# A change to a kernel

A Trainium2 kernel in raw Bass. Each change is traced through the code before it is run; then its result is given, and at the end why.

## The inputs

From the reference program:

~~~python
kernel_name = 'mk_adaln_d1_jaxref_r8_ad3f20'
_drawn_inputs = setup_inputs
def setup_inputs(seed: int=0):
    np.random.seed(seed)
    _w = jnp.asarray
    def _L0_attn_setup():
        import jax, jax.numpy as jnp
        import numpy as np
        NUM_HEADS = 16
        LN_EPS = 1e-05
        key = jax.random.key(seed)
        ks = jax.random.split(key, 5)
        B, S, E = (4, 128, 128)
        x = jax.random.normal(ks[0], (B, S, E), dtype=jnp.float32)
        Wq = jax.random.normal(ks[1], (E, E), dtype=jnp.float32) * E ** (-0.5)
        Wk = jax.random.normal(ks[2], (E, E), dtype=jnp.float32) * E ** (-0.5)
        Wv = jax.random.normal(ks[3], (E, E), dtype=jnp.float32) * E ** (-0.5)
        Wo = jax.random.normal(ks[4], (E, E), dtype=jnp.float32) * E ** (-0.5)
        gamma = jnp.ones((E,), dtype=jnp.float32)
        beta = jnp.zeros((E,), dtype=jnp.float32)
        return {'x': x, 'Wq': Wq, 'Wk': Wk, 'Wv': Wv, 'Wo': Wo, 'gamma': gamma, 'beta': beta}
    _L0_attn_in = _L0_attn_setup()
    def _L0_ffn_setup():
        import jax, jax.numpy as jnp
        import numpy as np
        E, K = (8, 2)
        key = jax.random.key(seed)
        ks = jax.random.split(key, 5)
        B, S, H, I = (2, 128, 128, 512)
        scale_h = 1.0 / np.sqrt(H)
        scale_i = 1.0 / np.sqrt(I)
        return {'hidden_states': jax.random.normal(ks[0], (B, S, H), jnp.float32), 'conf_w': jax.random.normal(ks[1], (E, H), jnp.float32) * 0.1 * scale_h, 'conf_b': jnp.zeros((E,), jnp.float32), 'gate_w': jax.random.normal(ks[2], (E, I, H), jnp.float32) * scale_h, 'up_w': jax.random.normal(ks[3], (E, I, H), jnp.float32) * scale_h, 'down_w': jax.random.normal(ks[4], (E, H, I), jnp.float32) * scale_i, 'wealth': jnp.ones((E,), jnp.float32)}
    _L0_ffn_in = _L0_ffn_setup()
    _L0_c = _w((lambda *s: np.random.randn(*s).astype(np.float32) * 0.05)(8, 128))
    _L0_wmod = _w((lambda *s: np.random.randn(*s).astype(np.float32) * 0.05)(128, 6 * 128) * 128 ** (-0.5))
    _d = {'L0_attn_x': _L0_attn_in['x'], 'L0_attn_Wq': _L0_attn_in['Wq'], 'L0_attn_Wk': _L0_attn_in['Wk'], 'L0_attn_Wv': _L0_attn_in['Wv'], 'L0_attn_Wo': _L0_attn_in['Wo'], 'L0_attn_gamma': _L0_attn_in['gamma'], 'L0_attn_beta': _L0_attn_in['beta'], 'L0_ffn_conf_w': _L0_ffn_in['conf_w'], 'L0_ffn_conf_b': _L0_ffn_in['conf_b'], 'L0_ffn_gate_w': _L0_ffn_in['gate_w'], 'L0_ffn_up_w': _L0_ffn_in['up_w'], 'L0_ffn_down_w': _L0_ffn_in['down_w'], 'L0_ffn_wealth': _L0_ffn_in['wealth'], 'L0_c': _L0_c, 'L0_wmod': _L0_wmod}
    _x0 = _d['L0_attn_x']
    _d['L0_attn_x'] = jax.random.normal(jax.random.fold_in(jax.random.key(seed), 1), (8, 512, 128), dtype=_x0.dtype)
    del _x0
    return _d
def setup_inputs(seed=0):
    import zlib
    import numpy as np
    out = dict(_drawn_inputs(seed))
    spreads = {'L0_attn_gamma': (1.0, 0.2),
     'L0_attn_beta': (0.0, 0.33),
     'L0_ffn_conf_b': (0.0, 0.1),
     'L0_ffn_wealth': (1.0, 0.2)}
    factors = {}
    for name, (base, spread) in spreads.items():
        noise = np.random.default_rng([zlib.crc32(name.encode()), seed]).standard_normal(out[name].shape)
        drawn = base * np.exp(spread * noise) if base else spread * noise
        out[name] = jnp.asarray(drawn.astype(out[name].dtype))
    for name, factor in factors.items():
        out[name] = (out[name] * factor).astype(out[name].dtype)
    return out
~~~

## The kernel

This version passes the check below. Parts that the changes do not touch are left out, as marked.

~~~python
from contextlib import ExitStack
import concourse.bass as bass
from concourse import mybir
ALU = mybir.AluOpType
ACT = mybir.ActivationFunctionType
AX = mybir.AxisListType
F32 = mybir.dt.float32
BF16 = mybir.dt.bfloat16
I32 = mybir.dt.int32
P = 128
B = 8
S = 512
E = 128
# ... lines 14 to 16 left out
G = 4
J = H // G
NT = B * TB
PARTS = 3
MPARTS = 2
KROWS = D * PARTS * PARTS
KALL = MPARTS + KROWS
TRIO = 3
KMASK = KALL + -(-P // TRIO)
SPAN = 50
FAINT = -24
PAT = 64
# ... lines 29 to 34 left out
NBANKS, TBANKS = 4, 2
# ... lines 36 to 74 left out
def adaln_attention_moe(nc, x, cT, wmod, wqT, wkT, wvT, woT, gamma, beta,
                        confT, conf_b, wealth, gateT, upT, downT, out):
    qd = nc.dram_tensor("q_parts_dram", [B * E, PARTS, PARTS, S], BF16, kind="Internal").ap()
    kd = nc.dram_tensor("k_parts_dram", [B * E, PARTS, PARTS, S], BF16, kind="Internal").ap()
    xd = nc.dram_tensor("dispatched", [XROWS, ROW], F32, kind="Internal").ap()
    yd = nc.dram_tensor("expert_out", [YROWS, E], F32, kind="Internal").ap()
    with ExitStack() as ctx:
        def sb(name, shape, dt=F32):
            return ctx.enter_context(nc.sbuf_tensor(name, shape, dt))
# ... lines 84 to 88 left out
        psT = ctx.enter_context(nc.psum_tensor("psT", [P, TBANKS, 512], F32))
        psO = ctx.enter_context(nc.psum_tensor("psO", [P, 512], F32))
        psM = ctx.enter_context(nc.psum_tensor("psM", [P, 512], F32))
# ... lines 92 to 99 left out
        qparts = sb("qparts", [P, PARTS, S], BF16)
        kparts = sb("kparts", [P, PARTS, S], BF16)
        qres = sb("qres", [P, S])
        kres = sb("kres", [P, S])
        hT = sb("hT", [P, S])
        xn = sb("xn", [P, TB, E])
        oT = sb("oT", [P, S])
        on = sb("on", [P, TB, E])
# ... lines 108 to 127 left out
        zero_b = sb("zero_b", [P, P], BF16)
        qpat = sb("qpat", [P, P], BF16)
        kpat = sb("kpat", [P, P], BF16)
# ... lines 131 to 133 left out
        csil = sb("csil", [P, B])
        modT = sb("modT", [P, 2, B])
        mod8 = sb("mod8", [B, 4, E])
        modbc = sb("modbc", [P, B, 4, E])
        wq = sb("wq", [P, E])
        wk = sb("wk", [P, E])
# ... lines 140 to 164 left out
        bids, masked_b, t2, t3, first, second, both = (
            sb(n, [P, TB, NX]) for n in ("bids", "masked_b", "t2", "t3", "first", "second", "both"))
# ... lines 167 to 172 left out
        base = sb("base", [P, NX])
# ... lines 174 to 218 left out
        zeroed, ident_ready, vaug_set = sem("zeroed"), sem("ident_ready"), sem("vaug_set")
        pat_chain, pat_ready, qpat_set, kpat_set, ones_set, ones_in = (
            sem("pat_chain"), sem("pat_ready"), sem("qpat_set"), sem("kpat_set"), sem("ones_set"), sem("ones_in"))
        c_exp, c_silu, c_chain = sem("c_exp"), sem("c_silu"), sem("c_chain")
        modT_full, modT_ready, mod8_full, mod8_chain, mod8_ready = (
            sem("modT_full"), sem("modT_ready"), sem("mod8_full"), sem("mod8_chain"), sem("mod8_ready"))
        bc_full, bc_ready = sem("bc_full"), sem("bc_ready")
        st_chain, rs_chain, rs_ready, xn_ready = sem("st_chain"), sem("rs_chain"), sem("rs_ready"), sem("xn_ready")
        sx_chain, sx_ready = sem("sx_chain"), sem("sx_ready")
        xT_full, hT_ready = sem("xT_full"), sem("hT_ready")
        q_full, q_hi, q_r1, q_mid, q_parts = sem("q_full"), sem("q_hi"), sem("q_r1"), sem("q_mid"), sem("q_parts")
        k_full, k_hi, k_r1, k_mid, k_parts = sem("k_full"), sem("k_hi"), sem("k_r1"), sem("k_mid"), sem("k_parts")
        v_full, v_tmp, v_ready = sem("v_full"), sem("v_tmp"), sem("v_ready")
        qk_out = sem("qk_out")
        st_in = [sem(f"stack_in{g}") for g in range(G)]
        nat_full, nat_done = sem("nat_full"), sem("nat_done")
        m_chain, m_parts, mT_full, m_row = sem("m_chain"), sem("m_parts"), sem("mT_full"), sem("m_row")
        m_in = [sem(f"m_in{g}") for g in range(G)]
# ... lines 237 to 243 left out
        banks = [psN[:, i] for i in range(NBANKS)] + [psT[:, i] for i in range(TBANKS)]
        psG, psU, psX = banks[0:2], banks[2:4], banks[5][:, 0:P]
        psY = psO[:, 0:E]
        psF = banks[0:4]
        abs8, clamp8, sign8 = (probs[0:B, 1, i * 4 * E:(i + 1) * 4 * E].rearrange("p (i e) -> p i e", i=4)
                               for i in range(3))
        wm = probs[:, 0, 0:6 * E]
# ... lines 251 to 266 left out
        sg, hh = ([carve(space_p, FF) for _ in range(2)] for _ in range(2))
        ew = [carve(space_w, 2, FF) for _ in range(2)]
        xgT = [carve(space_p, P) for _ in range(2)]
        over_thr = passed_by[:, 0:NX * NT].rearrange("p (e i) -> p e i", e=NX)
        xg = [carve(space_k, ROW) for _ in range(U)]
        ysb = [carve(space_k, E) for _ in range(U)]
        padrows = carve(space_q, 2 * NX, ROW)
# ... lines 274 to 279 stand in the diff
              for b in range(B)]
        def slots_of(b):
            return slots_last if isinstance(b, int) and b == B - 1 else slots
        passed = {e: sem(f"passed_{e}") for e in ("sp", "pe", "dve", "pool")}
        def hold(name, eng, s, value):
            eng.wait_ge(s, value)
            if not isinstance(value, int):
                eng.sem_inc(passed[name], 1)
        def step_at(b, g, n):
            return b + (g + n) // G, (g + n) % G
        def has_earlier(b):
            return not (isinstance(b, int) and b == 0)
        def there(b, g, n):
            return not isinstance(b, int) or 0 <= G * b + g + n < STEPS
        def has_batch(b):
            return not isinstance(b, int) or 0 <= b < B
        EARLY = 4
        LATER = {0: 4, 1: 5, 2: 6, 4: 7}
        def all_steps(step):
            for s in range(STEPS):
                step(s // G, s % G)
# ... lines 301 to 309 left out
        def _(sp):
# ... lines 311 to 314 left out
            sp.dma_start(wm, wmod).then_inc(wm_in, 16)
            for dst, src in ((wq, wqT), (wk, wkT), (wv, wvT), (wo, woT)):
                sp.dma_start(dst[:], src).then_inc(w_in, 16)
# ... lines 318 to 322 left out
            sp.dma_start(wealth_bc[:], wealth.broadcast_to([P, NX])).then_inc(fc_in, 16)
            for b in range(2, B):
                x_load(b)
            def parts_out(b, parts, ready, dst):
                hold("sp", sp, ready, b + 1)
                for i in range(PARTS):
                    sp.dma_start(dst(bass.ds(b * E, E), i), parts[:]).then_inc(qk_out, 16)
            def q_out(b):
# ... lines 331 to 339 stand in the diff
            def max_rows(b, g):
                hold("sp", sp, m_row, 4 * b + g + 1)
                for a in range(MPARTS):
                    sp.dma_start(qst[g][a:a + 1].rearrange("p j (n t) -> p (j n) t", t=P),
                                 mrow[a * J * TB:(a + 1) * J * TB, :]).then_inc(m_in[g], 16)
            def step(b, g):
                if there(b, g, -1) and there(b, g, 3):
                    if g == 1:
                        hold("sp", sp, qk_out, 96 * (b + 2))
                    hold("sp", sp, t_full, UNITS * (4 * b + g))
                    stacks_in(*step_at(b, g, 3))
                if there(b, g, 1):
                    max_rows(*step_at(b, g, 1))
                if g == 0 and has_batch(b + 1):
                    q_out(b + 1)
                    k_out(b + 1)
                if isinstance(b, int) and 1 <= G * b + g <= 6:
                    for i in (2 * (G * b + g - 1), 2 * (G * b + g - 1) + 1):
                        dst, src = ((gu_w[:, :, 0], gateT), (gu_w[:, :, 1], upT), (down_w, downT))[i // 4]
                        e = slice(i % 4 * (NX // 4), (i % 4 + 1) * (NX // 4))
                        sp.dma_start(dst[:, e], src[:, e]).then_inc(ew_in, 16)
            sp.wait_ge(ones_set, 1)
# ... lines 362 to 374 stand in the diff
                j = U * i + u
                if not (isinstance(i, int) and i == 0):
                    hold("sp", sp, xgT_full, j - U + 1)
                    hold("sp", sp, dsc_chain, 5 * (j - U + 1))
# ... lines 379 to 410 left out
        def _(pe):
            bank = [None]
            def take(free=None):
                if bank[0] is not None:
                    pe.wait_ge(*bank[0])
                bank[0] = free
# ... lines 417 to 429 left out
            def scores(b, g, u):
# ... lines 431 to 433 left out
                if not (isinstance(b, int) and UNITS * (4 * b + g) + u < ago):
                    pe.wait_ge(exp_done, UNITS * (4 * b + g) + u + 1 - ago)
                for col, j, blk in exp_blocks(u):
                    if blk < TB - 1:
                        pe.matmul(psT[:, u % TBANKS, col + P:col + S - P * blk], kst[g][0:KALL, j, blk * P:(blk + 1) * P],
                                  qst[g][0:KALL, j, (blk + 1) * P:S], start=True, stop=True)
                    mm = pe.matmul(psT[:, u % TBANKS, col:col + P], kst[g][0:KMASK, j, blk * P:(blk + 1) * P],
                                   qst[g][0:KMASK, j, blk * P:(blk + 1) * P], start=True, stop=True)
                mm.then_inc(t_full, 1)
            def values(b, g, c):
                if c == 0:
                    if g == 0:
                        pe.wait_ge(v_ready, b + 1)
                    if not (isinstance(b, int) and b == 0 and g == 0):
                        pe.wait_ge(oT_ready, 4 * b + g)
                blk = CHUNKS[c]
                base, stride, units = probs_block(blk)
                pe.wait_ge(exp_done, UNITS * (4 * b + g) + units)
                w = S - P * blk
                for j in range(J):
                    o = base + stride * j
                    mm = pe.matmul(psO[32 * j:32 * j + 32, blk * P:S], vaug[:, blk, g * J + j, :],
                                   probs[:, g % 2, o:o + w], start=(c == 0), stop=(c == TB - 1))
                mm.then_inc(pv_done, 1)
            def turn_values(b, g):
                take((og_done, 4 * b + g + 1))
                pe.wait_ge(oT_ready, 4 * b + g + 1)
                for n in range(TB):
                    mm = pe.transpose(psM[:, n * P:(n + 1) * P], oT[:, n * P:(n + 1) * P], identf[:])
                mm.then_inc(og_full, 1)
            def turn_max(b, g):
                take((m_row, 4 * b + g + 1))
                hold("pe", pe, m_parts, 4 * b + g + 1)
                pe.transpose(psM[:].bitcast(BF16)[0:MPARTS * J * TB, 0:P], mparts[:].rearrange("p a j n -> p (a j n)"),
                             identb[:]).then_inc(mT_full, 1)
            def turn_x(b):
                take((hT_ready, b + 1))
                pe.wait_ge(xn_ready, b + 1)
                for n in range(TB):
                    mm = pe.transpose(psM[:, n * P:(n + 1) * P], xn[:, n, :], identf[:])
                mm.then_inc(xT_full, 1)
            def project_q(b):
# ... lines 476 to 483 stand in the diff
                    mm = pe.matmul(psM[:, n * P:(n + 1) * P], hT[:, n * P:(n + 1) * P], wv[:], start=True, stop=True)
                mm.then_inc(v_full, 1)
            def turn_attn(b):
                take((lnT_ready, b + 1))
                pe.wait_ge(onn_ready, b + 1)
                for n in range(TB):
                    mm = pe.transpose(psM[:, n * P:(n + 1) * P], onn[:, n, :], identf[:])
                mm.then_inc(lnT_full, 1)
            def project_o(b):
                take((proj_ready, b + 1))
                for n in range(TB):
                    mm = pe.matmul(psM[:, n * P:(n + 1) * P], lnT[:, n * P:(n + 1) * P], wo[:], start=True, stop=True)
                mm.then_inc(wo_full, 1)
            def spread(b, bank):
                pe.matmul(bank, rowsel[:, b, :], mod8[:].rearrange("p i e -> p (i e)"),
                          start=True, stop=True).then_inc(bc_full, 1)
            def turn_h(b):
                if h_bank(b) is psM:
                    take((h2T_ready, b + 1))
                pe.wait_ge(h2_ready, b + 1)
                for n in range(TB):
                    mm = pe.transpose(h_bank(b)[:, n * P:(n + 1) * P], rows_of(b)[:, n, 0:E], identf[:])
                mm.then_inc(h2T_full, 1)
            def experts(b):
                if h_bank(b) is psM:
                    take((z_ready, b + 1))
                else:
                    pe.wait_ge(h2T_ready, b + 1)
                pe.matmul(h_bank(b)[:, 0:TB * NX], onesrow[:], confb[:].unsqueeze(1).broadcast_to([1, TB, NX]),
# ... lines 513 to 517 left out
            def rank(b):
                if h_bank(b) is psM:
                    take((r_chain, LINKS * b + 21))
# ... lines 521 to 526 left out
            def count_head():
                take((head_counted, 1))
                pe.wait_ge(taken_chain, 5 * FULL_B + 1)
                pe.matmul(psM[:, 0:NX], ones[:], taken[:, TB], start=True, stop=True).then_inc(count_full, 1)
            def count_all():
                take()
                pe.wait_ge(taken_chain, 5 * B + 1)
                pe.matmul(psM[:, 0:NX], ones[:], taken[:, TB], start=True, stop=True).then_inc(count_full, 1)
            def step(b, g):
                for k in range(NAT):
# ... lines 537 to 552 left out
                    if isinstance(b, int) and k == 9 and 4 * b + g in LATER:
                        take((bc_ready, LATER[4 * b + g] + 1))
                        spread(LATER[4 * b + g], psM[:])
# ... lines 556 to 568 left out
                        if g == 1 and k == 6:
                            project_v(b + 1)
                    if has_batch(b - 1):
                        if g == 2 and k == 7:
# ... lines 573 to 586 stand in the diff
            pe.wait_ge(hT_ready, 1)
            project_q(0)
# ... lines 589 to 594 stand in the diff
                spread(b, psT[:, b % TBANKS])
            pe.wait_ge(ones_in, 16)
            for k in range(NAT):
                nat(0, 0, k)
# ... lines 599 to 630 left out
            def turn_in(i, u):
                j, par = U * i + u, u % 2
                pe.wait_ge(xg_in[u], 16 * (i + 1))
                if not (isinstance(i, int) and j == 0):
                    pe.wait_ge(xgT_ready, j)
                pe.transpose(psX, xg[u][:, 0:E], identf[:]).then_inc(xgT_full, 1)
            def gate_up(i, u):
# ... lines 638 to 642 left out
                for half, bank, full in ((0, psG, g_full), (1, psU, u_full)):
# ... lines 644 to 646 left out
                    mm.then_inc(full, 1)
# ... lines 648 to 680 left out
        def _(act):
            act.wait_ge(c_in, 16)
            nc.scalar.activation(cse[:], cs[:], ACT.Exp, scale=-1.0).then_inc(c_exp, 1)
            def q_pattern(g):
                nc.scalar.activation(qst[g][PAT:P].rearrange("p j (n t) -> p (j n) t", t=P),
                                     qpat[PAT:P].unsqueeze(1).broadcast_to([P - PAT, J * TB, P]), ACT.Copy
# ... lines 687 to 697 left out
            def x_norm(b, tiles):
                if 0 in tiles:
                    if isinstance(b, int) and b == 2:
# ... lines 701 to 714 left out
                                                bias=shiftO[:, n:n + 1])
                if TB - 1 in tiles:
                    last.then_inc(onn_ready, 1)
            def shift_in(b):
# ... lines 719 to 729 stand in the diff
                    act.wait_ge(v_ready, b)
                nc.scalar.activation(vtmp[:].rearrange("p n h d -> p (n h d)"), psM[:], ACT.Copy).then_inc(v_tmp, 1)
            def place_v(b):
                act.wait_ge(v_tmp, b + 1)
                if isinstance(b, int) and b == 0:
# ... lines 735 to 737 left out
                nc.scalar.activation(vaug[:, :, :, 0:D], vtmp[:], ACT.Copy).then_inc(v_ready, 1)
            def keep_max(b, g):
                act.wait_ge(mT_full, 4 * b + g + 1)
                s = 4 * b + g
                if not (isinstance(b, int) and s == 0):
                    pb, pg = (b, g - 1) if g else (b - 1, G - 1)
                    act.wait_ge(m_in[pg], 16 * MPARTS * (pb + 1))
                nc.scalar.activation(mrow[:], psM[:].bitcast(BF16)[0:MPARTS * J * TB, 0:P], ACT.Copy).then_inc(m_row, 1)
            def exps(b, g, u):
                act.wait_ge(t_full, UNITS * (4 * b + g) + u + 1)
                if u == 0 and not (isinstance(b, int) and 4 * b + g < 2):
                    act.wait_ge(pv_done, 16 * b + 4 * g - 4)
                nc.scalar.activation(probs[:, g % 2, 512 * u:512 * (u + 1)], psT[:, u % TBANKS, :], ACT.Exp,
                                     scale=SOFTMAX_SCALE).then_inc(exp_done, 1)
            def keep_values(b, g):
                act.wait_ge(pv_done, 16 * b + 4 * g + 4)
                if not (isinstance(b, int) and 4 * b + g < 1):
                    act.wait_ge(og_full, 4 * b + g)
                nc.scalar.activation(oT[:], psO[:], ACT.Copy).then_inc(oT_ready, 1)
            def keep_attn(b):
                act.wait_ge(lnT_full, b + 1)
                nc.scalar.activation(lnT[:], psM[:], ACT.Identity, scale=gam[:, 0:1], bias=bet[:, 0:1]
                                     ).then_inc(lnT_ready, 1)
            def keep_spread(b, bank):
                act.wait_ge(bc_full, b + 1)
                nc.scalar.activation(modbc[:, b].rearrange("p i e -> p (i e)"), bank, ACT.Copy).then_inc(bc_ready, 1)
            def keep_h(b):
# ... lines 765 to 767 left out
                nc.scalar.activation(h2T[:], h_bank(b)[:], ACT.Copy).then_inc(h2T_ready, 1)
            def keep_z(b):
                act.wait_ge(z_full, b + 1)
                if has_earlier(b):
                    act.wait_ge(r_chain, LINKS * (b - 1) + 1 if isinstance(b, int) else LINKS * b)
# ... lines 773 to 777 left out
            def step(b, g):
                for k in range(NAT):
                    if g == 0 and k == 0 and has_batch(b + 1) and not (isinstance(b, int) and b == 0):
                        high(b + 1, q_full, qparts, q_hi)
# ... lines 782 to 785 left out
                    if isinstance(b, int) and k == 9 and 4 * b + g in LATER:
                        keep_spread(LATER[4 * b + g], psM[:])
# ... lines 788 to 806 left out
                    if has_batch(b + 1):
                        if g == 0 and k == 5:
                            high(b + 1, k_full, kparts, k_hi)
# ... lines 810 to 813 left out
                    if g == 3 and k in (1, 2, 3, 5) and has_batch(b + 2):
                        x_norm(b + 2, ((1, 2, 3, 5).index(k),))
            act.wait_ge(pat_ready, 1)
            for g in range(2):
                q_pattern(g)
# ... lines 819 to 825 stand in the diff
            place_v(0)
            for b in range(EARLY):
                keep_spread(b, psT[:, b % TBANKS])
            keep_max(0, 0)
            shift_in(1)
            high(1, q_full, qparts, q_hi)
# ... lines 832 to 852 left out
            def keep_weights(i, u):
                j, par = U * i + u, u % 2
                e = act.value_load(tile_w_i[0:1, bass.ds(j, 1)], min_val=0, max_val=NX - 1)
                if not (isinstance(i, int) and j < 2):
                    act.wait_ge(u_full, j - 1)
                nc.scalar.activation(ew[par][:].rearrange("p k f -> p (k f)"),
                                     gu_w[:, bass.ds(e, 1)].rearrange("p o k f -> p (o k f)"), ACT.Copy).then_inc(ew_ready, 1)
            def silu(i, u):
                j, par = U * i + u, u % 2
                act.wait_ge(g_full, j + 1)
                if not (isinstance(i, int) and j < 2):
# ... lines 864 to 894 left out
        def _(dve):
            V = nc.vector
            def k_pattern(g):
                V.tensor_copy(kst[g][PAT:P].rearrange("p j (n t) -> p (j n) t", t=P),
                              kpat[PAT:P].unsqueeze(1).broadcast_to([P - PAT, J * TB, P])).then_inc(kpat_set, 1)
# ... lines 900 to 904 left out
            nc.vector.tensor_tensor(csil[:], cs[:], cse[:], ALU.mult).then_inc(c_silu, 1)
# ... lines 906 to 908 left out
            def mean_var(s6, m2, chain, b, used):
                if used is not None and has_earlier(b):
# ... lines 911 to 914 left out
            def norm(src, m2, rs, dst, done, tiles):
                for n in tiles:
                    last = V.tensor_scalar(dst[:, n, :], src[:, n, :], m2(n), rs(n), ALU.subtract, ALU.mult)
                if TB - 1 in tiles:
                    last.then_inc(done, 1)
# ... lines 920 to 930 left out
            def max_high(b, g):
                s = 4 * b + g
                hold("dve", dve, nat_done, NAT * (4 * b + g + 1))
                if not (isinstance(b, int) and s == 0):
                    hold("dve", dve, mT_full, s)
                nc.vector.tensor_reduce(mparts[:, 0], negm[:, g % 2].unsqueeze(3), axis=AX.X, op=ALU.max).then_inc(m_chain, 1)
            def max_low(b, g):
                hold("dve", dve, m_chain, 4 * b + g + 1)
                nc.vector.tensor_tensor(mparts[:, 1], negm[:, g % 2], mparts[:, 0], ALU.subtract).then_inc(m_parts, 1)
# ... lines 940 to 950 stand in the diff
                    hold("dve", dve, m_parts, 4 * b + g - 1)
                blocks = nat_blocks(k)
                w = blocks[0][3]
                dst = negm[:, g % 2, blocks[0][1]:blocks[-1][1] + 1, blocks[0][2]]
                src = psN[:, k % NBANKS, 0:w * len(blocks)].rearrange("p (h s) -> p h s", s=w)
                nc.vector.tensor_reduce(dst, src, axis=AX.X, op=ALU.max, negate=True).then_inc(nat_done, 1)
            def normalise(b, g):
                dve.wait_ge(og_full, 4 * b + g + 1)
                v = psM[:].rearrange("p (n j c) -> p n j c", n=TB, j=J)
# ... lines 960 to 963 left out
                nc.vector.tensor_tensor(on[:, :, g * J * D:(g + 1) * J * D].rearrange("p n (j d) -> p n j d", j=J),
                                        v[:, :, :, 0:D], rec[:].unsqueeze(3).broadcast_to([P, TB, J, D]),
                                        ALU.mult).then_inc(og_done, 1)
            def gate_out(b):
                dve.wait_ge(wo_full, b + 1)
                if not (isinstance(b, int) and b == 0):
                    dve.wait_ge(x1_ready, b)
                nc.vector.tensor_tensor(proj[:], psM[:].rearrange("p (n e) -> p n e", n=TB),
                                        modbc[:, b, 0:1, :].broadcast_to([P, TB, E]), ALU.mult).then_inc(proj_ready, 1)
# ... lines 973 to 975 left out
            def over(ap, shape):
                return ap.unsqueeze(2).broadcast_to(shape)
            grid = [P, TB, NX]
            def route(b, i):
                def done(n):
# ... lines 981 to 987 left out
                if i == 1:
                    done(1)
                    last(V.reciprocal(t3[:], t2[:]))
                if i == 2:
                    done(2)
                    last(V.tensor_tensor(bids[:], t3[:], wealth_bc[:].unsqueeze(1).broadcast_to(grid), ALU.mult))
# ... lines 994 to 1049 left out
            def step(b, g):
                for k in range(NAT):
# ... lines 1052 to 1109 left out
                    if (b, g, k) == (B - 1, 0, 7):
                        dve.wait_ge(count_full, 1)
                        V.tensor_tensor(counts[:], psM[:, 0:NX], full_base[:], ALU.subtract).then_inc(head_counted, 1)
# ... lines 1113 to 1118 left out
                    if (b, g, k) == (B - 1, 2, 9):
                        table(slice(0, N1), nfull, None)
                        V.nop().then_inc(tiles_ready, 1)
# ... lines 1122 to 1132 left out
            def tiles_of(n):
                link(V.tensor_tensor(over_thr, over(counts[:], [P, NX, NT]), thr[:].unsqueeze(1).broadcast_to([P, NX, NT]),
# ... lines 1135 to 1142 left out
            def head_shares():
                own = nhead[:, 0:NX]
                link(V.tensor_tensor(own, nfull[:], cums[1][:, 4:], ALU.subtract))
                link(V.tensor_scalar(own, own, float(N1), 0.0, ALU.add, ALU.max))
                link(V.tensor_tensor(own, own, nfull[:], ALU.min))
            def table(js, n, first):
# ... lines 1149 to 1152 left out
                link(V.tensor_tensor(v, over(jv[:, 0:w], wide), cums[1][:, 4:].unsqueeze(1).broadcast_to(wide), ALU.is_ge))
                link(V.tensor_reduce(tile_e[:, js], v, axis=AX.X, op=ALU.add))
                link(V.tensor_tensor(v, v, n[:].unsqueeze(1).broadcast_to(wide), ALU.mult))
                link(V.tensor_reduce(used, v, axis=AX.X, op=ALU.add))
                if first is None:
                    link(V.tensor_tensor(used, jv[:, 0:w], used, ALU.subtract))
                else:
                    link(V.scalar_tensor_tensor(out=used, in0=jv[:, 0:w], scalar=first, in1=used, op0=ALU.add,
                                                op1=ALU.subtract))
                link(V.tensor_scalar(row, tile_e[:, js], float(REGION), None, ALU.mult))
                link(V.scalar_tensor_tensor(out=tile_row_i[:, js], in0=used, scalar=float(P), in1=row,
                                            op0=ALU.mult, op1=ALU.add))
                link(V.tensor_scalar(tile_w_i[:, js], tile_e[:, js], float(NX - 1), None, ALU.min))
            x_stats(0)
# ... lines 1167 to 1182 stand in the diff
                nc.vector.scalar_tensor_tensor(out=abs8[:, i, :], in0=mod8[:, i, :], scalar=-1.0, in1=mod8[:, i, :],
                                               op0=ALU.mult, op1=ALU.max).then_inc(mod8_chain, 1)
                nc.vector.tensor_scalar(sign8[:, i, :], mod8[:, i, :], 0.0, 2.0, ALU.is_ge, ALU.mult).then_inc(mod8_chain, 1)
            dve.wait_ge(mod8_chain, 5)
            for i in (0, 3):
                nc.vector.tensor_scalar_max(clamp8[:, i, :], abs8[:, i, :], 0.25).then_inc(mod8_chain, 1)
            dve.wait_ge(mod8_chain, 7)
            for i in (0, 3):
                nc.vector.scalar_tensor_tensor(out=mod8[:, i, :], in0=sign8[:, i, :], scalar=-1.0, in1=clamp8[:, i, :],
                                               op0=ALU.add, op1=ALU.mult).then_inc(mod8_chain, 1)
            nc.vector.tensor_scalar_add(mod8[:, 2, :], mod8[:, 2, :], 1.0).then_inc(mod8_chain, 1)
            dve.wait_ge(mod8_chain, 10)
            nc.vector.nop().then_inc(mod8_ready, 1)
# ... lines 1196 to 1198 left out
            for dst, src in ((pri, pri_i), (base, base_i), (thr, thr_i), (jv, jv_i), (part, part_i), (tok, tok_i)):
                link(V.tensor_copy(dst[:], src[:]))
            link(V.tensor_scalar(part0[:], part[:], 0.0, None, ALU.is_equal))
            link(V.tensor_scalar(taken[:, TB], base[:], part0[:, 0:1], None, ALU.mult))
            V.nop().then_inc(taken_chain, 1)
            link(V.tensor_scalar_add(full_base[:], base[:], float(P) - 0.5))
# ... lines 1205 to 1214 left out
            dve.wait_ge(rs_ready, 2)
# ... lines 1216 to 1220 left out
            residue(1, q_hi, qparts, qres, q_r1, q_parts)
            middle(1, qres, qparts, q_r1, q_mid)
# ... lines 1223 to 1225 left out
            def ahead(j):
# ... lines 1227 to 1257 left out
                if j == 18:
                    dve.wait_ge(count_full, 2)
                    link(V.tensor_copy(padslots[:], psM[:, 0:NX]))
                    V.nop().then_inc(dispatch_ready, 1)
# ... lines 1262 to 1267 left out
                if j == 20:
                    table(slice(N1, FTILES), nfull, nhead[:, 0:1])
                    V.nop().then_inc(tiles_ready, 1)
# ... lines 1271 to 1332 left out
            for b in range(B):
# ... lines 1334 to 1337 left out
                V.tensor_tensor(yp[b][:, 0], total, modbc[:, b, 3:4, :].broadcast_to([P, TB, E]), ALU.mult
                                ).then_inc(c2_chain, 1)
        @block.gpsimd
        def _(pool):
            gp = nc.gpsimd
            gp.memset(neghalf[:], -0.5).then_inc(zeroed, 1)
            gp.memset(identf[:], 0.0).then_inc(zeroed, 1)
            gp.memset(identb[:], 0.0).then_inc(zeroed, 1)
            gp.memset(zero_b[:], 0.0).then_inc(zeroed, 1)
            gp.memset(rowsel, 0.0).then_inc(zeroed, 1)
            hold("pool", pool, zeroed, 5)
            gp.affine_select(out=identf[:], in_=identf[:], compare_op=ALU.not_equal, fill=1.0, base=0,
                             pattern=[[-1, P]], channel_multiplier=1).then_inc(ident_ready, 1)
            gp.affine_select(out=identb[:], in_=identb[:], compare_op=ALU.not_equal, fill=1.0, base=0,
                             pattern=[[-1, P]], channel_multiplier=1).then_inc(ident_ready, 1)
            gp.memset(ones_b[:], 1.0).then_inc(ones_set, 1)
            def pattern(t, fills, done):
                off = KALL - PAT
                for i, fill in enumerate(fills):
                    gp.affine_select(out=t[PAT:P], in_=t[PAT:P], compare_op=ALU.not_equal, fill=fill, base=TRIO * off - i,
                                     pattern=[[1, P]], channel_multiplier=-TRIO).then_inc(pat_chain, 1)
                    pool.wait_ge(pat_chain, done + i + 1)
            pool.wait_ge(ident_ready, 2)
            gp.memset(qpat[PAT:P], 0.0).then_inc(pat_chain, 1)
# ... lines 1362 to 1374 stand in the diff
                n = neghalf[:, 0] if len(ve.shape) == 2 else neghalf[:, 0:ve.shape[1]]
                gp.tensor_tensor(rs, ve, n, ALU.pow).then_inc(ready, 1)
            def x_inv(batches, n):
                pool.wait_ge(st_chain, 8 * batches.stop)
                inv_std(mv[:, batches, :, 1], vare[:, batches], rstd[:, batches], (rs_chain, n), rs_ready)
            def x_shift(batches):
                gp.tensor_scalar(shiftX[:, batches], mv[:, batches, :, 0], -1.0, None, ALU.mult).then_inc(sx_chain, 1)
                pool.wait_ge(rs_ready, 3)
                pool.wait_ge(sx_chain, 1)
                gp.tensor_tensor(shiftX[:, batches], shiftX[:, batches], rstd[:, batches], ALU.mult).then_inc(sx_ready, 1)
            def inv_shift(m2, ve, rs, sh, src_chain, used, chain, ready, b):
# ... lines 1386 to 1391 left out
                gp.tensor_tensor(sh[:], sh[:], rs[:], ALU.mult).then_inc(ready, 1)
# ... lines 1393 to 1396 left out
            def low(b, res, parts, mid, done):
                hold("pool", pool, mid, b + 1)
                gp.tensor_tensor(parts[:, 2, :], res[:], parts[:, 1, :], ALU.subtract).then_inc(done, 1)
# ... lines 1400 to 1402 left out
            def h_scale(b):
                hold("pool", pool, xr_ready, b + 1)
                gp.tensor_tensor(xn2[:], xn2[:], modbc[:, b, 2:3, :].broadcast_to([P, TB, E]), ALU.mult).then_inc(h2_chain, 1)
            def h_shift(b):
                hold("pool", pool, h2_chain, b + 1)
                if has_earlier(b) and rows_of(b) is rows:
                    hold("pool", pool, dispatched, 16 * 2 * TB * b)
                gp.tensor_tensor(rows_of(b)[:, :, 0:E], xn2[:], modbc[:, b, 1:2, :].broadcast_to([P, TB, E]), ALU.add).then_inc(h2_ready, 1)
# ... lines 1411 to 1430 left out
            def step(b, g):
                if g == 0 and has_batch(b - 2):
                    h_scale(b - 2)
                if g == 0 and has_batch(b + 1) and has_earlier(b):
                    low(b + 1, qres, qparts, q_mid, q_parts)
# ... lines 1436 to 1446 left out
                if g == 0 and has_batch(b + 1):
                    low(b + 1, kres, kparts, k_mid, k_parts)
                scatter_step(b, g, 3)
                if isinstance(b, int) and (b, g) == (0, 1):
                    x_inv(slice(2, B), 3)
                    x_shift(slice(2, B))
# ... lines 1453 to 1458 stand in the diff
            hold("pool", pool, vaug_set, 1)
            gp.memset(vaug[:, :, :, D:D + 1], 1.0).then_inc(vaug_set, 1)
            gp.memset(onesrow[:], 1.0).then_inc(f_const, 1)
            gp.memset(ones[:], 1.0).then_inc(f_zero, 1)
# ... lines 1463 to 1468 stand in the diff
            gp.iota(jv_i[:], pattern=[[1, FTILES]], base=0, channel_multiplier=0)
            gp.iota(part_i[:], pattern=[[0, 1]], base=0, channel_multiplier=1)
# ... lines 1471 to 1478 stand in the diff
            L = B - 1
            h_scale(L - 1)
            o_inv(L)
            h_shift(L - 1)
# ... lines 1483 to 1544 left out
~~~

## The check

Each version is built for the chip and then run in the instruction-level simulator with its race detector on. The run must end, and the outputs must be finite and agree with the reference within bounds. A version can fail by a data race, a semaphore race, a deadlock, NaN or inf, wrong values, a read of memory that it has not written, or a refusal by the build. The simulator fills memory that was never written with NaN and refuses most reads of bytes that still belong to an earlier tile.

## Change 1, to the kernel above

~~~diff
--- before.py
+++ after.py
@@ -274,6 +274,10 @@
         rows_last = carve(space_k, TB, ROW)
         def h_bank(b):
             return psT[:, 0] if isinstance(b, int) and b == B - 2 else psM
+        def k_bank(b):
+            return psT[:, 0] if isinstance(b, int) and b == 0 else psM
+        mod_bank = psT[0:B, 1]
+        WARM = 36
         def rows_of(b):
             return rows_last if isinstance(b, int) and b == B - 1 else rows
         yp = [probs[:, b // 4, b % 4 * 2 * TB * E:(b % 4 + 1) * 2 * TB * E].rearrange("p (k n e) -> p k n e", k=2, n=TB)
@@ -331,9 +335,13 @@
                 parts_out(b, qparts, q_parts, lambda rows, i: qd[rows, :, i, :])
             def k_out(b):
                 parts_out(b, kparts, k_parts, lambda rows, i: kd[rows, i, :, :])
-            def stacks_in(b, g):
+            def max_zero(g):
                 sp.dma_start(qst[g][0:MPARTS].rearrange("p j (n t) -> p (j n) t", t=P),
                              zero_b[0:MPARTS].unsqueeze(1).broadcast_to([MPARTS, J * TB, P])).then_inc(st_in[g], 16)
+            def stacks_in(b, g):
+                max_zero(g)
+                parts_in(b, g)
+            def parts_in(b, g):
                 for dst, src in ((qst[g], qd), (kst[g], kd)):
                     sp.dma_start(dst[MPARTS:KALL], src[bass.ds(b * E + g * J * D, J * D)]
                                  .rearrange("(j d) a b t -> (d a b) j t", j=J)).then_inc(st_in[g], 16)
@@ -362,13 +370,22 @@
             sp.dma_start(kst_all[0:MPARTS].rearrange("p g j (n t) -> p (g j n) t", t=P),
                          ones_b[:].unsqueeze(1).broadcast_to([MPARTS, H * TB, P])).then_inc(ones_in, 16)
             sp.wait_ge(zeroed, 5)
-            q_out(0)
-            k_out(0)
+            for g in range(G):
+                max_zero(g)
+            def part_out(parts, ready, i, dst):
+                sp.wait_ge(ready, 1)
+                sp.dma_start(dst, parts[:, i, :].unsqueeze(1).broadcast_to([P, PARTS, S])).then_inc(qk_out, 16)
+            part_out(qparts, q_hi, 0, qd[0:E, 0, :, :])
+            part_out(qparts, q_mid, 1, qd[0:E, 1, :, :])
+            part_out(kparts, k_hi, 0, kd[0:E, :, 0, :])
+            part_out(qparts, q_parts, 2, qd[0:E, 2, :, :])
+            part_out(kparts, k_mid, 1, kd[0:E, :, 1, :])
+            part_out(kparts, k_parts, 2, kd[0:E, :, 2, :])
             hold("sp", sp, qk_out, 96)
             for g in range(G):
                 sp.wait_ge(qpat_set, g + 1)
                 sp.wait_ge(kpat_set, g + 1)
-                stacks_in(0, g)
+                parts_in(0, g)
             max_rows(0, 0)
             all_steps(step)
             def tile_in(i, u):
@@ -476,8 +493,9 @@
                 take((q_r1, b + 1))
                 pe.matmul(psM[:], wq[:], hT[:], start=True, stop=True).then_inc(q_full, 1)
             def project_k(b):
-                take((k_r1, b + 1))
-                pe.matmul(psM[:], wk[:], hT[:], start=True, stop=True).then_inc(k_full, 1)
+                if k_bank(b) is psM:
+                    take((k_r1, b + 1))
+                pe.matmul(k_bank(b)[:], wk[:], hT[:], start=True, stop=True).then_inc(k_full, 1)
             def project_v(b):
                 take((v_tmp, b + 1))
                 for n in range(TB):
@@ -573,14 +591,16 @@
                             project_o(b - 1)
                     if (b, g, k) == (B - 1, 0, 6):
                         count_head()
+            pe.wait_ge(zeroed, 4)
+            for _ in range(WARM):
+                pe.matmul(psO[:, 0:P], zero_b[:], zero_b[:], start=True, stop=True)
             pe.wait_ge(wm_in, 16)
             pe.wait_ge(c_silu, 1)
             take((modT_ready, 1))
             for i in range(2):
                 mm = pe.matmul(psM[:, i * B:(i + 1) * B], wm[:, i * E:(i + 1) * E], csil[:], start=True, stop=True)
             mm.then_inc(modT_full, 1)
-            take((mod8_chain, 1))
-            pe.matmul(psM[0:B, :], csil[:], wm[:, 2 * E:6 * E], start=True, stop=True).then_inc(mod8_full, 1)
+            pe.matmul(mod_bank, csil[:], wm[:, 2 * E:6 * E], start=True, stop=True).then_inc(mod8_full, 1)
             pe.wait_ge(ident_ready, 2)
             pe.wait_ge(w_in, 96)
             turn_x(0)
@@ -589,6 +609,7 @@
             project_k(0)
             project_v(0)
             pe.wait_ge(mod8_ready, 2)
+            pe.wait_ge(k_r1, 1)
             for b in range(EARLY):
                 if b >= TBANKS:
                     pe.wait_ge(bc_ready, b - TBANKS + 1)
@@ -719,11 +740,11 @@
                 act.wait_ge(xT_full, b + 1)
                 nc.scalar.activation(hT[:], psM[:], ACT.Identity, scale=modT[:, 1, bass.ds(b, 1)],
                                      bias=modT[:, 0, bass.ds(b, 1)]).then_inc(hT_ready, 1)
-            def high(b, full, parts, done):
+            def high(b, full, parts, done, bank=psM):
                 act.wait_ge(full, b + 1)
                 if not (isinstance(b, int) and b == 0):
                     act.wait_ge(qk_out, 96 * b)
-                nc.scalar.activation(parts[:, 0, :], psM[:], ACT.Copy).then_inc(done, 1)
+                nc.scalar.activation(parts[:, 0, :], bank[:], ACT.Copy).then_inc(done, 1)
             def keep_v(b):
                 act.wait_ge(v_full, b + 1)
                 if not (isinstance(b, int) and b == 0):
@@ -819,7 +840,7 @@
             act.wait_ge(modT_ready, 1)
             shift_in(0)
             high(0, q_full, qparts, q_hi)
-            high(0, k_full, kparts, k_hi)
+            high(0, k_full, kparts, k_hi, k_bank(0))
             for g in range(2, G):
                 q_pattern(g)
             keep_v(0)
@@ -940,11 +961,11 @@
             def middle(b, res, parts, r1, mid):
                 hold("dve", dve, r1, b + 1)
                 nc.vector.tensor_copy(parts[:, 1, :], res[:]).then_inc(mid, 1)
-            def residue(b, hi, parts, res, done, split):
+            def residue(b, hi, parts, res, done, split, bank=psM):
                 dve.wait_ge(hi, b + 1)
                 if not (isinstance(b, int) and b == 0):
                     dve.wait_ge(split, b)
-                nc.vector.tensor_tensor(res[:], psM[:], parts[:, 0, :], ALU.subtract).then_inc(done, 1)
+                nc.vector.tensor_tensor(res[:], bank[:], parts[:, 0, :], ALU.subtract).then_inc(done, 1)
             def maxima(b, g, k):
                 dve.wait_ge(nat_full, NAT * (4 * b + g) + k + 1)
                 if k == 0 and not (isinstance(b, int) and 4 * b + g < 2):
@@ -1167,16 +1188,16 @@
             dve.wait_ge(modT_full, 1)
             nc.vector.tensor_scalar_add(modT[:, 1, :], psM[:, B:2 * B], 1.0).then_inc(c_chain, 1)
             nc.vector.tensor_copy(modT[:, 0, :], psM[:, 0:B]).then_inc(modT_ready, 1)
-            dve.wait_ge(mod8_full, 1)
-            nc.vector.tensor_copy(mod8[:].rearrange("p i e -> p (i e)"), psM[0:B, :]).then_inc(mod8_chain, 1)
             dve.wait_ge(rs_ready, 1)
             x_norm(0)
+            dve.wait_ge(mod8_full, 1)
+            nc.vector.tensor_copy(mod8[:].rearrange("p i e -> p (i e)"), mod_bank).then_inc(mod8_chain, 1)
             dve.wait_ge(pat_ready, 2)
             k_pattern(0)
             k_pattern(1)
             residue(0, q_hi, qparts, qres, q_r1, q_parts)
             middle(0, qres, qparts, q_r1, q_mid)
-            residue(0, k_hi, kparts, kres, k_r1, k_parts)
+            residue(0, k_hi, kparts, kres, k_r1, k_parts, k_bank(0))
             middle(0, kres, kparts, k_r1, k_mid)
             dve.wait_ge(mod8_chain, 1)
             for i in (0, 3):
@@ -1362,13 +1383,6 @@
             pool.wait_ge(pat_chain, 1)
             pattern(qpat, (2.0 ** SPAN, 1.0, 2.0 ** -SPAN), 1)
             gp.nop().then_inc(pat_ready, 1)
-            gp.memset(kpat[PAT:P], -2.0 ** (FAINT + 2 * SPAN)).then_inc(pat_chain, 1)
-            pool.wait_ge(pat_chain, 5)
-            gp.affine_select(out=kpat[PAT:P], in_=kpat[PAT:P], compare_op=ALU.is_ge, fill=0.0, base=TRIO * (KALL - PAT) - TRIO,
-                             pattern=[[1, P]], channel_multiplier=-TRIO).then_inc(pat_chain, 1)
-            pool.wait_ge(pat_chain, 6)
-            pattern(kpat, (-2.0 ** (FAINT - SPAN), -2.0 ** FAINT, -2.0 ** (FAINT + SPAN)), 6)
-            gp.nop().then_inc(pat_ready, 1)
             def inv_std(m2, ve, rs, chain, ready):
                 gp.tensor_scalar(ve, m2, EPS, None, ALU.add).then_inc(chain[0], 1)
                 hold("pool", pool, *chain)
@@ -1453,6 +1467,13 @@
                 if g == 2 and has_batch(b - 1):
                     add_attn(b - 1)
             x_inv(slice(0, 1), 1)
+            gp.memset(kpat[PAT:P], -2.0 ** (FAINT + 2 * SPAN)).then_inc(pat_chain, 1)
+            pool.wait_ge(pat_chain, 5)
+            gp.affine_select(out=kpat[PAT:P], in_=kpat[PAT:P], compare_op=ALU.is_ge, fill=0.0, base=TRIO * (KALL - PAT) - TRIO,
+                             pattern=[[1, P]], channel_multiplier=-TRIO).then_inc(pat_chain, 1)
+            pool.wait_ge(pat_chain, 6)
+            pattern(kpat, (-2.0 ** (FAINT - SPAN), -2.0 ** FAINT, -2.0 ** (FAINT + SPAN)), 6)
+            gp.nop().then_inc(pat_ready, 1)
             gp.affine_select(out=rowsel, in_=rowsel, compare_op=ALU.not_equal, fill=1.0, base=0,
                              pattern=[[-1, B], [0, P]], channel_multiplier=1).then_inc(mod8_ready, 1)
             gp.memset(vaug[:], 0.0).then_inc(vaug_set, 1)
@@ -1463,6 +1484,8 @@
             pool.wait_ge(f_zero, 1)
             gp.affine_select(out=before_t[:], in_=ones[:], compare_op=ALU.is_ge, fill=0.0, base=-1,
                              pattern=[[1, P]], channel_multiplier=-1).then_inc(f_const, 1)
+            low(0, qres, qparts, q_mid, q_parts)
+            low(0, kres, kparts, k_mid, k_parts)
             gp.iota(pri_i[:], pattern=[[-1, NX]], base=NX, channel_multiplier=0)
             gp.iota(base_i[:], pattern=[[REGION, NX]], base=0, channel_multiplier=0)
             gp.iota(thr_i[:], pattern=[[P, NT]], base=0, channel_multiplier=0)
@@ -1471,8 +1494,6 @@
             gp.iota(tok_i[:].rearrange("p (b n) -> p b n", n=TB), pattern=[[P * PAIR, B], [1, TB]], base=0,
                     channel_multiplier=PAIR)
             gp.iota(padtok[:], pattern=[[P, 2 * NX]], base=2 * TOK, channel_multiplier=1).then_inc(f_const, 1)
-            low(0, qres, qparts, q_mid, q_parts)
-            low(0, kres, kparts, k_mid, k_parts)
             x_inv(slice(1, 2), 2)
             low(1, qres, qparts, q_mid, q_parts)
             all_steps(step)
~~~

### Trace

1. The hunks in order.
- H1: adds `k_bank` (`psT[:, 0]` for b = 0, else `psM`), `mod_bank = psT[0:B, 1]`, `WARM = 36`.
- H2: splits `stacks_in` into `max_zero` and `parts_in`; `qst`, `kst`, `st_in[g]`.
- H3: SP start: four early `max_zero(g)`, six `part_out` DMAs into `qd`/`kd` on `qk_out`, then `parts_in(0, g)`.
- H4: `project_k(0)` writes `psT[:, 0]` without `take`.
- H5: 36 matmuls of `zero_b` into `psO[:, 0:P]`; the mod8 matmul goes to `mod_bank`; `take((mod8_chain, 1))` is removed.
- H6: `pe.wait_ge(k_r1, 1)` before the `spread` loop.
- H7, H8, H9: `high` and `residue` take a bank; batch 0 of k reads `psT[:, 0]` on ACT.
- H10: DVE copies mod8 from `mod_bank` after `x_norm(0)`; `residue(0, k_hi, ...)` reads `psT[:, 0]`.
- H11, H12: the `kpat` block moves after `x_inv(slice(0, 1), 1)`.
- H13, H14: the two `low(0, ...)` calls move ahead of the iotas.

2. `st_in[g]` counts. Before, batch 0 gave zero, q and k DMAs, 48 per g. Now `max_zero` gives 16 and `parts_in` 32, again 48. Later steps still call `stacks_in`, which issues all three. `zero_b` is the fourth pool memset and `sp.wait_ge(zeroed, 5)` precedes its read. Do the early zero writes collide with `q_pattern`? `max_zero` writes partitions 0 to 1 and `q_pattern` writes `PAT:P`, 64 to 127, so they are disjoint. `max_rows(0, 0)` writes the same rows 0 to 1, behind `m_row`, which follows the `nat` matmuls; their wait on `st_in` is among the lines left out.

3. Do the `part_out` layouts match the old ones? The old q form writes `qd[rows, :, i, :] = parts[:]` for each i, so `qd[e, a, b] = qparts[e, a]`. The new form writes `qd[0:E, i, :, :]` from part i repeated, so `qd[e, i, b] = qparts[e, i]`, which is the same. The old k form gives `kd[e, a, b] = kparts[e, b]`; the new `kd[0:E, :, i, :]` holds part i for every a, also the same. Shapes are [128, 3, 512] bf16 on both sides, with no cast. The step-0 dimension is on the source, and the Trainium skill's "DMA: Bandwidth & Descriptors" allows a source to repeat, while a destination must name each element once, which these do.

4. The waits of `part_out`. Part 0 is written by `high` (`q_hi`, `k_hi`), part 1 by `middle` (`q_mid`, `k_mid`), part 2 by `low` (`q_parts`, `k_parts`). Each DMA waits on the semaphore of exactly the part it reads, at value 1. Six DMAs give 96, and `hold("sp", sp, qk_out, 96)` waits on the full sum. Batch 1's `high` overwrites part 0 only after `act.wait_ge(qk_out, 96 * b)` = 96, and `residue`, `middle` and `low` of batch 1 chain from it. SP issues batch 1's outputs only after its own wait at 96, so no other increment can fill that count.

5. `psM` and the `take` chain on PE. `take((modT_ready, 1))` stores the release. With the mod8 `take` gone, `turn_x(0)` calls `take((hT_ready, 1))` and waits `modT_ready >= 1` before overwriting `psM`. DVE reads `psM` twice: the add signals `c_chain`, the later copy signals `modT_ready`. The removed `take((mod8_chain, 1))` itself performed that same `modT_ready` wait before the old mod8 matmul overwrote `psM[0:B, :]`, columns 0 to 15 included. The Trainium skill's "PSUM — Partial Sum Buffer" gives VectorE a strict FIFO queue, so the copy is the last of the two reads issued; the wait is on that instruction's completion.

6. Continuing the chain: `project_q(0)` waits `hT_ready` 1 and stores `(q_r1, 1)`. `project_k(0)` skips `take`. `project_v(0)` then waits `q_r1` 1, the last reader of q in `psM` (`residue` waits `q_hi`, so ACT's read is also finished). For b = 1 onward `k_bank` returns `psM`, `is psM` holds, and the old chain applies. `h_bank` uses the same identity test.

7. `psT[:, 0]` holding k. Nothing uses bank 0 earlier. The matmul reads `hT` after `pe.wait_ge(hT_ready, 1)` and `wk` after `w_in` 96. The output is 512 fp32, one bank. ACT reads after `k_full` 1; DVE reads after `k_hi` 1, so the two engines never overlap on the bank. The next writer is `spread(0, psT[:, 0])`, now behind `pe.wait_ge(k_r1, 1)`, which `residue` raises on completion. Can batch 1's `project_q` overwrite anything k needs? It writes `psM`, which k no longer occupies for batch 0.

8. `psT[0:B, 1]` holding mod8. Shape [8, 512] from `csil` [128, 8] and `wm[:, 256:768]`, legal. DVE reads after `mod8_full` 1. The next writer is `spread(1, psT[:, 1])`, behind `mod8_ready` 2: one increment from the pool `rowsel` select, one from the DVE nop after `mod8_chain` 10, which includes the copy. Could `abs8`, `clamp8`, `sign8` disturb `wm`? They sit in `probs[:, 1]`, `wm` in `probs[:, 0]`. The first `exps` write into `probs[:, 0]` follows later PE matmuls through `t_full`.

9. The warm-up matmuls. `zeroed` counts five memsets; `pe.wait_ge(zeroed, 4)` is meant to cover `zero_b`, the fourth. Can 4 be reached by a different set? All five increments come from one engine. The memsets of `identf`, `identb` and `zero_b` span all 128 partitions, and each core runs its share in order. `rowsel`, the fifth, appears to cover only B partitions, though its definition is left out. The Trainium skill's "GPSIMD Engine Reference" says an instruction completes when all eight cores are done, idle cores sending a dummy request, and warns that cores are not held back between instructions. Since every core must finish the fifth after its share of the fourth, a count of 4 without `zero_b` does not arise from the printed lines. How the detector treats a wait below the total of 5 is not visible; `pat_chain` and `ident_ready` waits in this code also count pool increments one by one. The matmuls have bf16 operands, start=True, and write `psO`, whose next writer is `values`, also on PE in program order, with start at c == 0 clearing each quadrant.

10. Deadlock check. DVE: `x_norm(0)` needs `rs_ready` 1 from `x_inv`, which pool now reaches sooner. DVE then waits `pat_ready` 2; pool's `kpat` block depends only on its own `pat_chain`, with values 5, 6, then 7 to 9, unchanged since `inv_std` uses `rs_chain`. ACT's `pat_ready` 1 is still qpat's. Pool's `low(0, q)` needs `q_mid`, which needs no iota. PE's `k_r1` wait needs `k_hi`; ACT issues `high(0, k...)` before `keep_spread`. SP's waits `q_hi, q_mid, k_hi, q_parts, k_mid, k_parts` need only loads issued earlier, and `ones_set` comes early on pool. The iota consumers on DVE come after mod8, with waits among the lines left out; the `f_const` increments keep their order. No cycle appears.

11. Weighing. The DRAM layouts, DMA totals and bank hand-overs all close. The riskiest new access is `spread(0, psT[:, 0])` over k's projection, closed by `pe.wait_ge(k_r1, 1)`. The remaining doubts are the partial wait `zeroed` 4 and the `psM` release now resting on `modT_ready` ahead of `turn_x(0)`; neither leads to a fault on the printed lines. The version is expected to pass.

Verdict before the run: it passes the check (chance of passing: 80 in 100).

### Result

The version failed with a data race.

~~~text
RaceCondition: Serialization hazard (Pool instruction with Q7 core 4 writing SBUF partitions 64-79 then Pool instruction with Q7 core 0 writing SBUF partitions 64-79): the earlier instruction is Pool instruction #19 and engine Pool is only synchronized with Pool instructions through #18 when the current instruction issues; two Q7 cores both reading, or both writing, the same 16 SBUF partitions at the same time can corrupt data and hang the Pool engine (seen on trn2 hardware). Make the Pool engine wait for the earlier instruction's completion before it issues the current one.
Earlier instruction:
I-12355 :  PL TensorTensor wait:S[rs_chain]>=1 out=[dt.float32@rstd_set:[[32, 128], [1, 4]]] in=[dt.float32@vare_set:[[32, 128], [1, 4]], dt.float32@neghalf_set:[[32, 128], [1, 4]]] op=AluOpType.pow  update:S[rs_ready]++1
Current instruction:
I-12356 :  PL Memset out=[dt.bfloat16@kpat_set+8192:[[128, 64], [1, 128]]] mode=Const constant=58752  update:S[pat_chain]++1
~~~

## Trying a fix

The message pairs Pool #19, the `ALU.pow` that ends `inv_std` in `x_inv(slice(0, 1), 1)`, with the `kpat` memset next behind it. Q7 cores are counted from the operand's start: `rstd` starts at 0, so core 4 serves partitions 64-79; `kpat[PAT:P]` starts at 64, so core 0 serves them. The `rs_chain` wait reaches only #18, and nothing on Pool waits for the pow before the memset. Moving the `kpat` block behind `x_inv` set this off: at its old place, `pattern(qpat, ...)` had ended on a `pat_chain` wait. Pool must wait for `rs_ready` 1, which the pow raises, before the memset; this keeps the move. At the far end `pattern(kpat, ...)` closes with its own wait at 9, so the `rowsel` select needs none.

~~~diff
--- before.py
+++ after.py
@@ -1468,4 +1468,5 @@
                     add_attn(b - 1)
             x_inv(slice(0, 1), 1)
+            pool.wait_ge(rs_ready, 1)
             gp.memset(kpat[PAT:P], -2.0 ** (FAINT + 2 * SPAN)).then_inc(pat_chain, 1)
             pool.wait_ge(pat_chain, 5)
~~~

The wait holds the memset until the pow has completed, so cores 4 and 0 no longer meet on partitions 64-79. The pow depends only on work ahead of it, so no cycle arises, and the next `rs_ready` increments are issued by Pool after this wait. The first message may have hidden another fault: the partial `zeroed` wait of 4, or a left-out wait on the regrouped DMAs. Those doubts are small beside the direct cure. Chance of passing: 85 in 100.

The patched version passed the check.

The pass confirms that waiting for `rs_ready` 1 clears the reported hazard and that no second fault lay behind it for the checker; the patched version was not run on a chip. The patch cures the fault: the pow completes before the memset issues. It gives up the overlap of those two instructions and no part of the change. The printed code shows no other place to mend.

## Why change 1 failed

The deciding rule is the message's own: two Q7 cores must not both write, or both read, the same 16 partitions at once, even in different tensors. Consecutive Pool instructions are no barrier between cores, as the warning cited in step 9 has it. On trn2 such a meeting has been seen to corrupt data and hang the engine; whether it happens here depends on timing, and this version was not run on a chip.

The trace in hindsight. Step 10 visited the moved block only for deadlock: "pool's `kpat` block depends only on its own `pat_chain`". No step examined its new neighbour on Pool, the 128-partition pow into `rstd`. The printed code gave a hint: `pool.wait_ge(ident_ready, 2)` stands before `gp.memset(qpat[PAT:P], 0.0)` although that memset reads nothing of `identf` or `identb`. The `pat_chain` 4 wait that had stood ahead of the `kpat` memset now comes before the pow and does not cover it, and the moved memset gained no equivalent.

Step 9 quoted the warning about cores but applied it only to `zeroed`. Its remark that `ident_ready` waits count increments one by one gives no precedent for a partial wait: both printed waits use the full total, 2. Step 11's expectation of a pass was false: it named `spread(0, psT[:, 0])` the riskiest new access and left the moved memset out of its doubts.

The two doubts of step 11, `zeroed` 4 and the `modT_ready` release, stand unchanged in the patched version, so the checker accepts them; that settles nothing about the chip.

To carry over. When a Pool block is moved, check its new Pool neighbours: where a Pool instruction and an earlier one that Pool has not waited for both write, or both read, overlapping partitions from different start partitions (here 0 and 64), this checker wants a wait on the earlier one's completion before the later one issues, even for unrelated tensors.
